# A change to a kernel

A Trainium2 kernel in raw Bass. Each change is traced through the code before it is run; then its result is given, and at the end why.

## The inputs

From the reference program:

~~~python
kernel_name = 'mk_xattn_seq_d4_seqx_r8_3a2d96'
~~~

The reference program's inputs, by name, type and shape:

~~~text
x: float32 [8, 100, 128]
ctx_1024: float32 [8, 1444, 128]
mask_Bx1xSxS2_bf0: bool [8, 1, 100, 1444]
L0_xattn_wq: float32 [128, 128]
L0_xattn_wk: float32 [128, 128]
L0_xattn_wv: float32 [128, 128]
L0_xattn_wo: float32 [128, 128]
L0_xattn_bo: float32 [128]
L0_xattn_gq: float32 [128]
L0_xattn_gkv: float32 [128]
L1_xattn_Wq: float32 [128, 128]
L1_xattn_bq: float32 [128]
L1_xattn_Wk: float32 [128, 128]
L1_xattn_bk: float32 [128]
L1_xattn_Wv: float32 [128, 128]
L1_xattn_bv: float32 [128]
L1_xattn_Wo: float32 [128, 128]
L1_xattn_bo: float32 [128]
L1_xattn_gamma: float32 [128]
L1_xattn_beta: float32 [128]
L2_xattn_Wq: float32 [128, 128]
L2_xattn_bq: float32 [128]
L2_xattn_Wk: float32 [128, 128]
L2_xattn_bk: float32 [128]
L2_xattn_Wv: float32 [128, 128]
L2_xattn_bv: float32 [128]
L2_xattn_W1: float32 [512, 128]
L2_xattn_b1: float32 [512]
L2_xattn_W2: float32 [128, 512]
L2_xattn_b2: float32 [128]
L2_xattn_ln_g: float32 [128]
L2_xattn_ln_b: float32 [128]
L3_xattn_Wq: float32 [128, 128]
L3_xattn_bq: float32 [128]
L3_xattn_Wk: float32 [128, 128]
L3_xattn_bk: float32 [128]
L3_xattn_Wv: float32 [128, 128]
L3_xattn_bv: float32 [128]
L3_xattn_ln_gamma: float32 [128]
L3_xattn_ln_beta: float32 [128]
~~~

## The kernel

This version passes the check below. Parts that the changes do not touch are left out, as marked.

~~~python
from contextlib import ExitStack
import numpy as np
import concourse.bass as bass
from concourse import mybir
F32 = mybir.dt.float32
F16 = mybir.dt.float16
BF16 = mybir.dt.bfloat16
U8 = mybir.dt.uint8
I32 = mybir.dt.int32
ALU = mybir.AluOpType
ACT = mybir.ActivationFunctionType
AX = mybir.AxisListType.X
B, S, D = 8, 100, 128
KEYS = 1444
H, DH = 16, 8
T, HT = 4, 4
QW = HT * S
FF = 512
NCH = 12
LONG = KEYS - (KEYS // NCH) * NCH
ROWS = [KEYS // NCH + (c < LONG) for c in range(NCH)]
COL = [sum(ROWS[:c]) for c in range(NCH + 1)]
SPANS = [(0, 4, ROWS[0]), (4, NCH, ROWS[4])]
GROUPS = [range(0, 4), range(4, 8), range(8, 12)]
SCALE = float(DH) ** -0.5
MASKED = [-30000.0, -1e30]
VW = 2 * (DH + 1)
PAIRS = H // 2
PR, SR, RING = 10, 3, 4
PARTS = 96
TWO_ONES = float(np.ones(2, np.float16).view(np.float32)[0])
ROW = {n: i for i, n in enumerate(
    ["gq", "bo0", "bv1", "bo1", "g1", "b1", "bv2", "g2", "b2", "ff2", "bv3", "g3", "b3"])}
COLC = {n: i for i, n in enumerate(["gkv", "bk1", "bk2", "bk3", "bq2", "ffb0", "ffb1", "ffb2", "ffb3"])}
NG = [3, 3, 0, 3]
STEPS = [T * NCH, T * NCH, 0, T * NCH]
EPS = [1e-6, 1e-5, 1e-5, 1e-6]
NSTEP = NCH * T
AT = {"ct0": 0, "ct1": 3, "ct2": 6, "O": 7, "k0": 9, "k1": 12, "OT": 13, "k2": 15, "wo": 16, "xT": 17, "q": 19,
      "v0": 22, "v1": 24, "v2": 26, "mk0": 28, "mk1": 30, "mk2": 32, "scale": 30, "mt0": 36, "mt1": 37, "mn": 41}
AT2 = {"cx": 4, "kqv": 7, "s0": 17, "s1": 19, "s2": 21, "s3": 23, "e0": 27, "e1": 28, "e2": 29, "e3": 30,
       "pt0": 31, "pt1": 33, "pt2": 34, "pt3": 35, "a": 42, "o": 44, "out": 45}
AT2_FF = {"out": 0, "scale": 13, "at": 18, "h": 23, "w2": 29}
HOLD = {"smax": 1.6, "k": 3.0, "v": 2.0, "ct": 2.0, "O": 2.8, "q": 2.6, "xT": 1.6, "mt": 2.6, "mn": 1.6, "OT": 1.8,
        "wo": 1.8, "mk": 2.0, "cx": 1.8, "kqv": 3.0, "s": 1.8, "pt": 1.8, "a": 1.8, "o": 3.0, "at": 1.8, "h": 6.0, "w": 1.8,
        "flag": 2.0}
TOGETHER = 4
VALUES_AT = [j // TOGETHER * TOGETHER + TOGETHER + SR - 1 for j in range(NSTEP)]
LEAD = 13
ACC_AT = 3
class Unit:
    def __init__(self, layer, batch):
        self.L, self.batch = layer, batch
        self.par = batch % 2
        self.third = (B * (layer if layer < 2 else 2) + batch) % 3
    def rows_of(self, tile):
        return tile[:, self.batch, :]
def build(nc, ctx_in, ctxT_in, x_in, mask_in, w_qkv, w_o, w_1, w_2, rows_in, cols_in, bq_in, which_in, headmask_in, heads_in,
          ident_in, causal_in, out):
    with ExitStack() as es:
        def sb(name, shape, dt=F32):
            return es.enter_context(nc.sbuf_tensor(name, shape, dt))
        def psum(name, banks=1):
            return es.enter_context(nc.psum_tensor(name, [128, 512 * banks], F32))
        wq = sb("wq", [128, 4, T, PARTS])
        wk = sb("wk", [128, 4, D])
        wv = sb("wv", [128, 4, D])
        wk16 = sb("wk16", [128, 2, 4, D], F16)
        wv16 = sb("wv16", [128, 2, 4, D], F16)
        wo = sb("wo", [128, 2, D])
        w1 = sb("w1", [128, FF])
        w2 = sb("w2", [128, FF // 128, D])
        rows = sb("rows", [S, len(ROW), D])
        cols = sb("cols", [128, len(COLC)])
        bq = sb("bq", [32 + T, 4, PARTS])
        bq16 = sb("bq16", [32 + T, 4, PARTS], F16)
        which = sb("which", [32 + T, QW + 1])
        which16 = sb("which16", [32 + T, QW], F16)
        headmask = sb("headmask", [PARTS, HT + 1])
        headmask16 = sb("headmask16", [PARTS, HT], F16)
        ident = sb("ident", [128, 128])
        ident16 = sb("ident16", [128, 128], F16)
        identb = sb("identb", [128, 128], BF16)
        masked_by = sb("masked_by", [128, 2, 128], BF16)
        causal = sb("causal", [S, S])
        heads = sb("heads", [128, H])
        bq2 = sb("bq2", [128, 1])
        half = sb("half", [128, NCH])
        ones = sb("ones", [128, 1])
        anymask = sb("anymask", [128, B * S * KEYS // 128], U8)
        maskcount = sb("maskcount", [128, 1])
        maskflag = sb("maskflag", [1, 1], I32)
        xall = sb("xall", [S, B, D])
        ssqx = sb("ssqx", [S, B])
        rinvx = sb("rinvx", [S, B])
        mask8 = sb("mask8", [S, KEYS], U8)
        maskb = sb("maskb", [S, KEYS], BF16)
        maskmax = sb("maskmax", [128, 2, NCH, S], BF16)
        maskexp = sb("maskexp", [128, 2, NCH, S], BF16)
        nat = sb("nat", [128, NCH, D])
        sq = sb("sq", [128, NCH, D])
        ssq = sb("ssq", [128, NCH])
        rinv = sb("rinv", [128, NCH])
        ctf = sb("ctf", [128, KEYS])
        ct = sb("ct", [128, 2, 2, KEYS], F16)
        kp = sb("kp", [128, 2, KEYS], F16)
        krep = sb("krep", [PARTS + 1, 2, T, KEYS], F16)
        vx = sb("vx", [128, 2, NCH * PAIRS, VW])
        xT = sb("xT", [128, S])
        qh = sb("qh", [PARTS, T, S], F16)
        qs = sb("qs", [PARTS, T, S], F16)
        qx = sb("qx", [PARTS + 1, 3, T, HT, S], F16)
        mx = sb("mx", [128, 2, T * QW], F16)
        mneg = sb("mneg", [S, H], F16)
        mrow = sb("mrow", [H, S], F16)
        probs = sb("probs", [128, PR, QW])
        osb = sb("osb", [128, QW])
        osum = sb("osum", [S, 2, H])
        oatt = sb("oatt", [S, 2, D])
        oT = sb("oT", [128, S])
        y = sb("y", [S, 2, D])
        squared = sb("squared", [S, 2, D])
        mv = sb("mv", [S, 2, 2])
        vare = sb("vare", [S, 2])
        rstd = sb("rstd", [S, 2])
        xn = sb("xn", [S, 2, D])
        cx2 = sb("cx2", [128, 2, S])
        k2 = sb("k2", [128, 2, S])
        v2 = sb("v2", [S, H, DH + 1])
        kq16 = sb("kq16", [128, 2, 2, S], F16)
        kbd2 = sb("kbd2", [128, 2, H, S], F16)
        heads16 = sb("heads16", [128, H], F16)
        osb2 = sb("osb2", [128, QW])
        sc2 = sb("sc2", [S, H, S])
        max2 = sb("max2", [S, H])
        pT2 = sb("pT2", [S, H, S])
        att2 = sb("att2", [S, D])
        aT2 = sb("aT2", [128, S])
        hT = sb("hT", [128, FF // 128, S])
        outsb = sb("outsb", [S, D])
        kept = nc.dram_tensor("kept", (2, 128, 2, KEYS), F16, kind="Internal").ap()
        sexp = [psum(f"sexp{i}") for i in range(SR)]
        acc = psum("acc")
        ring = [psum(f"ring{i}") for i in range(RING)]
        G = NG
        one, no2 = [1, 1, 0, 1], [1, 1, 0, 0]
        PER = {
            "ctx_loaded": [32, 16, 0, 16], "row_power": [1, 0, 0, 0], "ctx_normal": [1, 0, 0, 0],
            "ct_filled": [3, 0, 0, 0], "ct_read": [3, 0, 0, 0], "ct_high": G, "ct_low": G, "k_filled": G, "k_high": G, "k_lo": G,
            "xT_filled": one, "xT_ready": one, "q_filled": one, "q_high": one,
            "q_parts": one, "q_spread": one, "v_filled": G, "v_ready": G,
            "mask_loaded": [0, 16, 0, 0], "mask_copied": [0, 3, 0, 0], "mk_filled": [0, 3, 0, 0],
            "mask_ready": [0, 3, 0, 0], "maskexp_in": [0, 32, 0, 0],
            "smax_ready": STEPS, "smax_used": STEPS, "mt_filled": [2, 2, 0, 2],
            "m_ready": [2, 2, 0, 2], "mn_filled": one, "mrow_ready": one, "mrow_in": [16, 16, 0, 16],
            "sexp_ready": STEPS, "probs_ready": STEPS, "pv_done": STEPS,
            "acc_copied": one, "o_filled": one, "o_read": one, "o_normal": [0, 1, 0, 0], "oT_filled": no2,
            "oT_ready": no2, "wo_filled": no2, "wo_read": no2,
            "var_ready": [0, 1, 0, 1], "rstd_ready": [0, 1, 0, 1], "x_next": no2, "out_ready": [0, 0, 0, 1],
            "out_sent": [0, 0, 0, 16],
            "own_power": [1, 0, 0, 0], "squares_ready": [1, 0, 0, 0], "own_o": [1, 1, 0, 3], "own_y": [0, 1, 0, 0],
            "own_ln": [0, 4, 0, 4], "own_rinv": [1, 0, 0, 0],
        }
        for g in range(3):
            PER[f"krep_in{g}"] = [16 * 3 * bool(n) for n in NG]
            PER[f"k_kept{g}"] = [16 * bool(n) for n in NG]
        for name, per in {"cx2_in": 16, "cx2_filled": 1, "cx2_read": 1, "kqv2_filled": 1, "kqv2_read": 1,
                          "kq2_high": 1, "kq2_low": 1, "kbd2_ready": 1, "s2_filled": 4, "s2_read": 4, "max2_ready": 4, "less2_ready": 4,
                          "exp2_ready": 4, "pt2_filled": 4, "pt2_read": 4, "a2_filled": 1, "a2_read": 1, "o2_filled": 1, "o2_read": 1,
                          "var2_ready": 1, "rstd2_ready": 1, "att2_ready": 1, "at2_filled": 1, "at2_read": 1,
                          "h2_filled": 1, "h2_read": 4, "w2_filled": 1, "w2_read": 1, "x2_next": 1, "own_2": 7}.items():
            PER[name] = [0, 0, per, 0]
        setup_names = ["const_in", "pool_ready", "ones_ready", "acc_zero", "wk_ready", "x_ready", "rest_ready", "x_power", "x_root", "setup",
                       "mask_in_all", "mask_counted", "flag_filled", "flag_ready"]
        sem = {name: es.enter_context(nc.semaphore(name)) for name in list(PER) + setup_names}
        READ = {"xT": ("xT_ready", 1), "q": ("q_parts", 1), "mn": ("mrow_ready", 1), "O": ("o_read", 1),
                "mt0": ("m_ready", 1), "mt1": ("m_ready", 2), "OT": ("oT_ready", 1), "wo": ("wo_read", 1), "cx2": ("cx2_read", 1), "kqv2": ("kqv2_read", 1),
                "a2": ("a2_read", 1), "o2": ("o2_read", 1), "at2": ("at2_read", 1), "h2": ("h2_read", 4), "w2": ("w2_read", 1)}
        for t in range(T):
            READ[f"s2{t}"] = ("s2_read", t + 1)
            READ[f"pt2{t}"] = ("pt2_read", t + 1)
        for g in range(3):
            READ[f"ct{g}"] = ("ct_read", g + 1)
            READ[f"k{g}"] = ("k_lo", g + 1)
            READ[f"v{g}"] = ("v_ready", g + 1)
            READ[f"mk{g}"] = ("mask_ready", g + 1)
        def at(name, u, k):
            return sem[name], max(B * sum(PER[name][:u.L]) + PER[name][u.L] * u.batch + k, 0)
        def groups():
            return [(list(g), COL[g[0]], COL[g[-1] + 1] - COL[g[0]], ROWS[g[0]]) for g in GROUPS]
        def chunk(c):
            return COL[c], ROWS[c]
        def tile_of(j):
            return divmod(j, T)
        def max_tile(s, j):
            u, i = (s.top, j + LEAD) if j + LEAD < NSTEP else (s.prep, j + LEAD - NSTEP)
            return (u, i) if u is not None else None
        def other_products(s, n, j):
            prep, top, post = s.prep, s.top, s.post
            uses = []
            for g in range(3):
                if prep is not None and prep.L == 0 and j == AT[f"ct{g}"]:
                    uses.append((f"ct{g}", prep))
                if prep is not None and j == AT[f"k{g}"]:
                    uses.append((f"k{g}", prep))
                if prep is not None and prep.L == 1 and j == AT[f"mk{g}"]:
                    uses.append((f"mk{g}", prep))
                if top is not None and j == AT[f"v{g}"]:
                    uses.append((f"v{g}", top))
            for use, u in (("O", post), ("OT", post), ("wo", post), ("xT", prep), ("q", prep), ("mt0", top), ("mt1", top),
                           ("mn", top)):
                if u is not None and j == AT[use] and not (use in ("OT", "wo") and u.L == 3):
                    uses.append((use, u))
            if s.att2 is not None:
                for use, name in (("cx2", "cx"), ("kqv2", "kqv"), ("s20", "s0"), ("pt20", "pt0"), ("s21", "s1"), ("pt21", "pt1"),
                                  ("s22", "s2"), ("pt22", "pt2"), ("s23", "s3"), ("pt23", "pt3")):
                    if j == AT2[name]:
                        uses.append((use, s.att2))
                if j == AT2["a"]:
                    uses.append(("a2", s.att2))
                if j == AT2["o"]:
                    uses.append(("o2", s.att2))
            if s.ff2 is not None:
                for use, name in (("at2", "at"), ("h2", "h"), ("w2", "w2")):
                    if j == AT2_FF[name]:
                        uses.append((use, s.ff2))
            if n == FLAG_STAGE and j == NSTEP - 1:
                uses.append(("flag", None))
            return uses
        class Stage:
            def __init__(self, ahead=None, load=None, prep=None, top=None, exp=None, post=None):
                self.load, self.prep, self.top, self.exp, self.post = load, prep, top, exp, post
                self.att2, self.ff2 = [Unit(2, u.batch) if u is not None and u.L == 3 else None
                                       for u in (ahead, load)]
        def stage_of(n, units):
            def unit(i):
                return units[i] if 0 <= i < len(units) else None
            return Stage(unit(n + 4) if n >= 0 else None, unit(n + 3), unit(n + 2), unit(n + 1), unit(n), unit(n - 1))
        def pipeline(units, run, first=-3, last=None):
            n = first
            last = len(units) if last is None else last
            while n <= last:
                run(stage_of(n, units), n)
                n += 1
        SLOT = {}
        def key(use, u):
            return (use, u.L, u.batch) if u is not None else use
        free_at = [0.0] * RING
        def place(s, n):
            for j in range(NSTEP):
                m = max_tile(s, j)
                uses = [(f"smax{m[1]}", m[0])] if m is not None else []
                for i, (use, u) in enumerate(uses + other_products(s, n, j)):
                    slot = min(range(RING), key=lambda k: free_at[k])
                    SLOT[key(use, u)] = slot
                    now = max(NSTEP * n + j + 0.25 * i, free_at[slot])
                    free_at[slot] = now + HOLD[use.rstrip("0123456789")]
        def bank(use, u):
            return ring[SLOT[key(use, u)]]
        held = [None] * RING
        def await_read(pe, i):
            if held[i] is None:
                return
            use, u = held[i]
            if use == "flag":
                pe.wait_ge(sem["flag_ready"], 1)
            elif use[:4] == "smax":
                pe.wait_ge(*at("smax_used", u, int(use[4:]) + 1))
            else:
                pe.wait_ge(*at(READ[use][0], u, READ[use][1]))
        UNITS = [Unit(layer, b) for layer in (0, 1, 3) for b in range(B)]
        FLAG_STAGE = 0
        MASK_STAGES = B - 2, 2 * B - 1
# ... lines 274 to 277 left out
            def batch_of(array, u):
                size = int(np.prod(array.shape[1:]))
                flat = array.rearrange(" ".join("abcd"[:len(array.shape)]) + " -> (" + " ".join(
                    "abcd"[:len(array.shape)]) + ")")
                return flat[u.batch * size:u.batch * size + size]
            def load(u):
                src = batch_of(ctx_in, u)
                sp.wait_ge(*at("ct_filled", u, 0))
                full = KEYS // NCH
                sp.dma_start(nat[0:full, :, :], src[0:full * NCH * D].rearrange("(p c d) -> p c d", c=NCH, d=D)
                             ).then_inc(sem["ctx_loaded"], 16)
                sp.dma_start(nat[full:full + 1, 0:LONG, :], src[full * NCH * D:KEYS * D].rearrange("(b c d) -> b c d", b=1, d=D)
                             ).then_inc(sem["ctx_loaded"], 16)
            def load_transposed(u, before):
                sp.wait_ge(*at("ct_low", before, 3))
                sp.dma_start(ctf[:, :], ctxT_in[u.batch]).then_inc(sem["ctx_loaded"], 16)
            def load2(u):
                sp.wait_ge(*at("kqv2_filled", u, 0))
                sp.dma_start(cx2[:, 0, :], ctxT_in[u.batch, :, 0:S]).then_inc(sem["cx2_in"], 16)
            def keep_keys(u, g):
                _, c0, n, _ = groups()[g]
                sp.wait_ge(*at("k_lo", u, g + 1))
                sp.wait_ge(*at(f"krep_in{g}", u, PER[f"krep_in{g}"][u.L] * -1))
                sp.dma_start(kept[u.par, :, :, c0:c0 + n], kp[:, :, c0:c0 + n]).then_inc(sem[f"k_kept{g}"], 16)
            def replicate(u, g, before, steps):
                _, c0, n, _ = groups()[g]
                sp.wait_ge(*at(f"k_kept{g}", u, 16))
                if before is not None:
                    sp.wait_ge(*at("sexp_ready", before, steps))
                for j, part in enumerate((0, 0, 1)):
                    sp.dma_start(krep[32 * j:32 * j + 32, u.par, :, c0:c0 + n],
                                 kept[u.par, :, part, c0:c0 + n].rearrange("(t r) n -> r t n", t=T)
                                 ).then_inc(sem[f"krep_in{g}"], 16)
            def mask_copies(u, before):
                sp.wait_ge(*at("sexp_ready", before, 1))
                sp.wait_ge(*at("mask_ready", u, 3))
                full = KEYS // NCH
                sp.dma_start(maskexp[0:full, u.par, :, :], maskmax[0:full, u.par, :, :]
                             ).then_inc(sem["maskexp_in"], 16)
                sp.dma_start(maskexp[full:full + 1, u.par, 0:LONG, :], maskmax[full:full + 1, u.par, 0:LONG, :]
                             ).then_inc(sem["maskexp_in"], 16)
            def maximum_row(u):
                sp.wait_ge(*at("mrow_ready", u, 1))
                sp.dma_start(qx[PARTS:PARTS + 1, u.third, :, :, :].rearrange("o t f s -> o (t f) s"), mrow[:, :]
                             ).then_inc(sem["mrow_in"], 16)
            def store(u):
                dst = batch_of(out, u)
                count = at("out_ready", u, 1)
                sp.wait_ge(*count)
                sp.dma_start(dst.rearrange("(s d) -> s d", d=D), outsb[:, :]
                             ).then_inc(sem["out_sent"], 16)
# ... lines 329 to 366 left out
            def run(s, n):
                stage(s, n)
                if n == -3:
                    load_constants()
                    sp.dma_start(anymask[:, :], mask_in.rearrange("b o s k -> (b o s k)").rearrange(
                        "(p n) -> p n", p=128)).then_inc(sem["mask_in_all"], 16)
# ... lines 373 to 376 left out
            def context(u, g, before):
                _, c0, n, _ = groups()[g]
                pool.wait_ge(*(at("ct_read", u, g + 1) if u.L == 0 else at("ctx_loaded", u, 16)))
                if g == 0 and before is not None:
                    pool.wait_ge(*at("v_filled", before, 3))
                pool.tensor_copy(ct[:, u.par, 0, c0:c0 + n], ctf[:, c0:c0 + n]).then_inc(sem["ct_high"], 1)
                pool.wait_ge(*at("ct_high", u, g + 1))
                pool.tensor_tensor(ct[:, u.par, 1, c0:c0 + n], ctf[:, c0:c0 + n], ct[:, u.par, 0, c0:c0 + n], ALU.subtract
                                   ).then_inc(sem["ct_low"], 1)
            def root(u):
                k, names = (1, ("var2_ready", "rstd2_ready")) if u.L == 2 else (0, ("var_ready", "rstd_ready"))
                pool.wait_ge(*at(names[0], u, 1))
                pool.tensor_tensor(rstd[:, k:k + 1], vare[:, k:k + 1], half[0:S, 0:1], ALU.pow).then_inc(sem[names[1]], 1)
# ... lines 390 to 399 left out
            def less_maximum(u, t):
                h = slice(HT * t, HT * t + HT)
                pool.wait_ge(*at("max2_ready", u, t + 1))
                pool.tensor_tensor(sc2[:, h, :], sc2[:, h, :], max2[:, h].unsqueeze(2).broadcast_to([S, HT, S]), ALU.add
                                   ).then_inc(sem["less2_ready"], 1)
            def spread(u, before):
                if before is not None:
                    pool.wait_ge(*at("sexp_ready", before, NSTEP))
                pool.wait_ge(*at("q_parts", u, 1))
                for t in range(T):
                    last = pool.tensor_tensor(qx[0:PARTS, u.third, t, :, :],
                                              qs[:, t, :].unsqueeze(1).broadcast_to([PARTS, HT, S]),
                                              headmask16[:, :].unsqueeze(2).broadcast_to([PARTS, HT, S]), ALU.mult)
                last.then_inc(sem["q_spread"], 1)
            def squares(u):
                pool.wait_ge(*at("ctx_loaded", u, 32))
                for c0, c1, r in SPANS:
                    last = pool.tensor_tensor(sq[0:r, c0:c1, :], nat[0:r, c0:c1, :], nat[0:r, c0:c1, :], ALU.mult)
                last.then_inc(sem["squares_ready"], 1)
# ... lines 419 to 461 left out
        def grouped(run, out, w, x, **flags):
            for g in range(0, out.shape[0], 32):
                m = min(32, out.shape[0] - g)
                last = run(out[g:g + m], w[:, g:g + m], x, **flags)
            return last
        @block.tensor
        def _(pe):
            def begin(use, u):
                slot = SLOT[key(use, u)]
                await_read(pe, slot)
                held[slot] = (use, u)
                return ring[slot]
            def context(u, g):
                if g == 0:
                    pe.wait_ge(*at("ctx_normal", u, 1))
                ps = begin(f"ct{g}", u)
                chunks, c0, _, r = groups()[g]
                for c in chunks:
                    to = chunk(c)[0] - c0
                    last = pe.transpose(ps[:, to:to + r], nat[0:r, c, :], ident[0:r, 0:r])
                last.then_inc(sem["ct_filled"], 1)
# ... lines 483 to 515 left out
            def inputs(u):
                if u is UNITS[0]:
                    pe.wait_ge(sem["x_ready"], 1)
                if u.L == 1:
                    pe.wait_ge(*at("x_next", Unit(0, u.batch), 1))
                if u.L == 3:
                    pe.wait_ge(*at("x2_next", Unit(2, u.batch), 1))
                ps = begin("xT", u)
                grouped(pe.matmul, ps[:, 0:S], u.rows_of(xall), ident[0:S, 0:S], start=True, stop=True).then_inc(sem["xT_filled"], 1)
# ... lines 525 to 536 left out
            def add_mask(ps, tile, which, c, r):
                return grouped(pe.matmul, ps.rearrange("p (h s) -> p h s", h=HT), masked_by[0:r, which, 0:r],
                               tile[0:r, c, :].unsqueeze(1).broadcast_to([r, HT, S]), start=False, stop=True,
                               skip_group_check=True)
            def columns(c):
                return ROWS[c] if c % 4 == 3 else 128
# ... lines 543 to 558 left out
                last.then_inc(sem["smax_ready"], 1)
            def maxima(u, i):
                n = chunk(0)[1]
                pe.wait_ge(*at("smax_used", u, NSTEP))
                ps = begin(f"mt{i}", u)
                for t in range(T):
# ... lines 565 to 569 left out
            def maximum_rows(u):
                pe.wait_ge(*at("m_ready", u, 2))
                ps = begin("mn", u)
                pe.transpose(ps[0:H, :].bitcast(F16)[:, 0:S], mneg[:, :], ident16[0:S, 0:S]
                             ).then_inc(sem["mn_filled"], 1)
            def exp_product(u, j, masks):
                c, t = tile_of(j)
                c0, r = chunk(c)
                if j == 0:
# ... lines 579 to 581 left out
                    if u.L == 1:
                        pe.wait_ge(*at("maskexp_in", u, 32))
                pe.wait_ge(*at("probs_ready", u, j - SR + 1))
                ps = sexp[j % SR]
                n = columns(c)
                last = grouped(pe.matmul, ps[0:n, 0:QW], krep[:, u.par, t, c0:c0 + n],
# ... lines 588 to 592 left out
            def values(u, j):
                c, t = tile_of(j)
                r = chunk(c)[1]
                if j == 0:
# ... lines 597 to 599 left out
                    pe.wait_ge(*at("acc_copied", u, 0))
                if VALUES_AT[j] >= NSTEP and j % TOGETHER == 0:
                    pe.wait_ge(*at("probs_ready", u, j + TOGETHER))
                for p in range(2):
                    q, side = 2 * (t % 2) + p, t // 2
                    last = pe.matmul(acc[32 * q:32 * q + VW, 2 * S * side:2 * S * side + 2 * S],
                                     vx[0:r, u.par, PAIRS * c + 2 * t + p, :],
                                     probs[0:r, j % PR, 2 * S * p:2 * S * p + 2 * S],
                                     start=(c == 0 and side == 0), stop=(c == NCH - 1), skip_group_check=True)
                last.then_inc(sem["pv_done"], 1)
            def output(u):
                pe.wait_ge(*at("acc_copied", u, 1))
                ps = begin("O", u)
                for t in range(T):
                    last = pe.transpose(ps[0:S, 128 * t:128 * t + 128], osb[:, S * t:S * t + S], ident[:, :])
                last.then_inc(sem["o_filled"], 1)
            def output_back(u):
                pe.wait_ge(*at("o_normal" if u.L else "o_read", u, 1))
                ps = begin("OT", u)
                grouped(pe.matmul, ps[:, 0:S], oatt[:, 0, :], ident[0:S, 0:S], start=True, stop=True).then_inc(sem["oT_filled"], 1)
            def project(u):
                pe.wait_ge(*at("oT_ready", u, 1))
                ps = begin("wo", u)
                grouped(pe.matmul, ps[0:S, 0:D], oT[:, :], wo[:, u.L, :], start=True, stop=True).then_inc(sem["wo_filled"], 1)
            def context_input2(u):
                pe.wait_ge(*at("x_next", Unit(1, u.batch), 1))
                ps = begin("cx2", u)
                grouped(pe.matmul, ps[:, 0:S], u.rows_of(xall), ident[0:S, 0:S], start=True, stop=True).then_inc(sem["cx2_filled"], 1)
            def keys_queries_values2(u):
                pe.wait_ge(*at("cx2_read", u, 1))
                pe.wait_ge(*at("cx2_in", u, 16))
                ps = begin("kqv2", u)
                grouped(pe.matmul, ps[:, 0:S], wk[:, 2, :], cx2[:, 0, :], start=True, stop=True)
                for t in range(T):
                    pe.matmul(ps[32 * t:32 * t + 32, S:2 * S], wq[:, 2, t, 0:32], cx2[:, 1, :], start=True, stop=True)
                grouped(pe.matmul, ps[0:S, 2 * S:2 * S + D], cx2[:, 0, :], wv[:, 2, :], start=True, stop=True
                        ).then_inc(sem["kqv2_filled"], 1)
# ... lines 637 to 645 left out
            def transposed2(u, t):
                pe.wait_ge(*at("exp2_ready", u, t + 1))
                ps = begin(f"pt2{t}", u)
                for h in range(HT):
                    last = pe.transpose(ps[0:S, S * h:S * h + S], sc2[:, HT * t + h, :], ident[0:S, 0:S])
                last.then_inc(sem["pt2_filled"], 1)
# ... lines 652 to 662 left out
            def output2(u):
                pe.wait_ge(*at("a2_read", u, 1))
                ps = begin("o2", u)
                for t in range(T):
                    last = pe.transpose(ps[0:S, 128 * t:128 * t + 128], osb2[:, S * t:S * t + S], ident[:, :])
                last.then_inc(sem["o2_filled"], 1)
            def attention_back2(u):
                pe.wait_ge(*at("att2_ready", u, 1))
                ps = begin("at2", u)
                grouped(pe.matmul, ps[:, 0:S], att2[:, :], ident[0:S, 0:S], start=True, stop=True).then_inc(sem["at2_filled"], 1)
            def hidden2(u):
                pe.wait_ge(*at("at2_read", u, 1))
                ps = begin("h2", u)
                for j in range(FF // 128):
                    last = grouped(pe.matmul, ps[:, S * j:S * j + S], w1[:, 128 * j:128 * j + 128], aT2[:, :], start=True,
                                   stop=True)
                last.then_inc(sem["h2_filled"], 1)
            def feed_forward2(u):
                pe.wait_ge(*at("h2_read", u, FF // 128))
                ps = begin("w2", u)
                for j in range(FF // 128):
                    last = grouped(pe.matmul, ps[0:S, 0:D], hT[:, j, :], w2[:, j, :], start=(j == 0), stop=(j == FF // 128 - 1),
                                   skip_group_check=True)
                last.then_inc(sem["w2_filled"], 1)
# ... lines 687 to 708 left out
            def flag_sum():
                pe.wait_ge(sem["mask_counted"], 1)
                ps = begin("flag", None)
                pe.matmul(ps[0:1, 0:1], maskcount[:, :], ones[:, :], start=True, stop=True
                          ).then_inc(sem["flag_filled"], 1)
# ... lines 714 to 752 left out
                        flag_sum()
            pe.wait_ge(sem["const_in"], 16 * 15)
            pipeline(UNITS, stage, last=MASK_STAGES[0] - 1)
            flag = pe.value_load(maskflag[0:1, 0:1])
            before = list(held)
            with pe.If(flag != 0):
                pipeline(UNITS, lambda s, n: stage(s, n, masks=True), *MASK_STAGES)
            held[:] = before
            with pe.Else():
                pipeline(UNITS, stage, *MASK_STAGES)
            pipeline(UNITS, stage, first=MASK_STAGES[1] + 1)
            held[:] = [None] * RING
        @block.scalar
        def _(act):
            def context(u, g, before):
                _, c0, n, _ = groups()[g]
                act.wait_ge(*at("ct_filled", u, g + 1))
                if g == 0 and before is not None:
                    act.wait_ge(*at("ct_low", before, 3))
                act.mul(ctf[:, c0:c0 + n], bank(f"ct{g}", u)[:, 0:n], cols[:, COLC["gkv"]:COLC["gkv"] + 1]
                        ).then_inc(sem["ct_read"], 1)
            def keys(u, g):
                _, c0, n, _ = groups()[g]
                if g == 0:
                    for i in range(3):
                        act.wait_ge(*at(f"k_kept{i}", u, 0))
                act.wait_ge(*at("k_filled", u, g + 1))
                dst, src = kp[:, 0, c0:c0 + n], bank(f"k{g}", u)[:, 0:n]
                bk = COLC[f"bk{u.L}"] if u.L else 0
                op = act.activation(dst, src, ACT.Identity, bias=cols[:, bk:bk + 1]) if u.L else act.copy(dst, src)
                op.then_inc(sem["k_high"], 1)
            def vals(u, g):
                chunks, _, _, r = groups()[g]
                if u is UNITS[0]:
                    act.wait_ge(sem["pool_ready"], 6)
                act.wait_ge(*at("v_filled", u, g + 1))
                a0, a1 = PAIRS * chunks[0], PAIRS * (chunks[-1] + 1)
                act.copy(vx[0:r, u.par, a0:a1, :].rearrange("p a (f e) -> p a f e", f=2)[:, :, :, 0:DH],
                         bank(f"v{g}", u)[0:r, 0:2 * DH * (a1 - a0)].rearrange("p (a f d) -> p a f d", f=2, d=DH)
                         ).then_inc(sem["v_ready"], 1)
            def mask_bytes(u, g):
                _, c0, n, _ = groups()[g]
                if g == 0:
                    act.wait_ge(*at("mask_loaded", u, 16))
                act.copy(maskb[:, c0:c0 + n], mask8[:, c0:c0 + n]).then_inc(sem["mask_copied"], 1)
            def mask(u, g):
                c0, r = GROUPS[g][0], ROWS[GROUPS[g][0]]
                act.wait_ge(*at("mk_filled", u, g + 1))
                act.copy(maskmax[0:r, u.par, c0:c0 + 4, :], bank(f"mk{g}", u)[0:r, :].bitcast(BF16)[:, 0:4 * S].rearrange(
                    "p (c s) -> p c s", c=4)).then_inc(sem["mask_ready"], 1)
            def inputs(u):
                act.wait_ge(*at("xT_filled", u, 1))
                act.copy(xT[:, :], bank("xT", u)[:, 0:S]).then_inc(sem["xT_ready"], 1)
            def queries(u):
                act.wait_ge(*at("q_filled", u, 1))
                act.wait_ge(*at("q_parts", u, 0))
                act.copy(qh[:, :, :], bank("q", u)[0:PARTS, 0:T * S].rearrange("p (t s) -> p t s", t=T)).then_inc(sem["q_high"], 1)
            def maximum_rows(u):
                act.wait_ge(*at("mn_filled", u, 1))
                act.wait_ge(*at("mrow_in", u, 0))
                act.copy(mrow[:, :], bank("mn", u)[0:H, :].bitcast(F16)[:, 0:S]).then_inc(sem["mrow_ready"], 1)
            def exps(u, j):
                r = chunk(j // T)[1]
                act.wait_ge(*at("pv_done", u, j - PR + 1))
                act.wait_ge(*at("sexp_ready", u, j + 1))
                act.activation(probs[0:r, j % PR, :], sexp[j % SR][0:r, 0:QW], ACT.Exp).then_inc(sem["probs_ready"], 1)
            def accumulated(u):
                act.wait_ge(*at("pv_done", u, STEPS[u.L]))
                act.copy(osb[:, :], acc[:, 0:QW]).then_inc(sem["acc_copied"], 1)
            def output_back(u):
                act.wait_ge(*at("oT_filled", u, 1))
                act.copy(oT[:, :], bank("OT", u)[:, 0:S]).then_inc(sem["oT_ready"], 1)
            def layer2(s, j):
                u = s.att2
                if u is not None:
                    if j == AT2["cx"]:
                        act.wait_ge(*at("cx2_filled", u, 1))
                        act.copy(cx2[:, 1, :], bank("cx2", u)[:, 0:S]).then_inc(sem["cx2_read"], 1)
                    if j == AT2["kqv"]:
                        act.wait_ge(*at("kqv2_filled", u, 1))
                        act.activation(k2[:, 0, :], bank("kqv2", u)[:, 0:S], ACT.Identity, bias=cols[:, COLC["bk2"]:COLC["bk2"] + 1])
                        act.activation(k2[:, 1, :], bank("kqv2", u)[:, S:2 * S], ACT.Identity, bias=bq2[:, :])
                        act.copy(v2[:, :, 0:DH], bank("kqv2", u)[0:S, 2 * S:2 * S + D].rearrange("s (h d) -> s h d", d=DH)
                                 ).then_inc(sem["kqv2_read"], 1)
                    for t in range(T):
                        if t == 0 and j == AT2["a"] + 1:
                            act.wait_ge(*at("a2_filled", u, 1))
                            act.copy(osb2[:, :], bank("a2", u)[:, 0:QW]).then_inc(sem["a2_read"], 1)
                        if j == AT2[f"e{t}"]:
                            h = slice(HT * t, HT * t + HT)
                            act.wait_ge(*at("less2_ready", u, t + 1))
                            act.activation(sc2[:, h, :], sc2[:, h, :], ACT.Exp).then_inc(sem["exp2_ready"], 1)
                        if j == AT2[f"pt{t}"]:
                            act.wait_ge(*at("pt2_filled", u, t + 1))
                            act.copy(pT2[:, HT * t:HT * t + HT, :].rearrange("p h s -> p (h s)"), bank(f"pt2{t}", u)[0:S, 0:QW]
                                     ).then_inc(sem["pt2_read"], 1)
                u = s.ff2
                if u is not None:
                    if j == AT2_FF["at"]:
                        act.wait_ge(*at("at2_filled", u, 1))
                        act.copy(aT2[:, :], bank("at2", u)[:, 0:S]).then_inc(sem["at2_read"], 1)
                    if j == AT2_FF["h"]:
                        act.wait_ge(*at("h2_filled", u, 1))
                        for i in range(FF // 128):
                            k = COLC["ffb0"] + i
                            act.activation(hT[:, i, :], bank("h2", u)[:, S * i:S * i + S], ACT.Gelu, bias=cols[:, k:k + 1]
                                           ).then_inc(sem["h2_read"], 1)
            def stage(s, n):
                for j in range(NSTEP):
                    if s.exp is not None:
                        exps(s.exp, j)
                    if s.post is not None and j == ACC_AT:
                        accumulated(s.post)
                    for g in range(3):
                        if s.prep is not None and s.prep.L == 0 and j == AT[f"ct{g}"]:
                            context(s.prep, g, s.top)
                        if s.prep is not None and j == AT[f"k{g}"]:
                            keys(s.prep, g)
                        if s.prep is not None and s.prep.L == 1 and j == AT[f"mk{g}"]:
                            mask(s.prep, g)
                        if s.top is not None and j == AT[f"v{g}"]:
                            vals(s.top, g)
                    if s.post is not None and s.post.L < 3 and j == AT["OT"]:
                        output_back(s.post)
                    if s.prep is not None and j == AT["xT"]:
                        inputs(s.prep)
                    if s.prep is not None and j == AT["q"]:
                        queries(s.prep)
                    for g in range(3):
                        if s.prep is not None and s.prep.L == 1 and j == AT[f"mk{g}"] - 4:
                            mask_bytes(s.prep, g)
                    layer2(s, j)
                    if n == FLAG_STAGE - 1 and j == AT["v2"] + 1:
                        act.wait_ge(sem["mask_in_all"], 16)
                        act.activation(anymask[:, :], anymask[:, :], ACT.Copy, accum_out=maskcount[:, :]
                                       ).then_inc(sem["mask_counted"], 1)
                    if s.top is not None and j == AT["mn"]:
                        maximum_rows(s.top)
                    if n == FLAG_STAGE and j == NSTEP - 1:
                        act.wait_ge(sem["flag_filled"], 1)
                        act.copy(maskflag[:, :], bank("flag", None)[0:1, 0:1]).then_inc(sem["flag_ready"], 1)
            act.wait_ge(sem["const_in"], 16 * 15)
            pipeline(UNITS, stage)
        @block.vector
        def _(dve):
            counted = {}
            def own(name, u, op):
                k = (name, u.L, u.batch)
                counted[k] = counted.get(k, 0) + 1
                assert counted[k] <= PER[name][u.L]
                op.then_inc(sem[name], 1)
            def settled(name, u):
                dve.wait_ge(*at(name, u, counted[name, u.L, u.batch]))
            def power(u, part):
                if part == 0:
                    dve.wait_ge(*at("squares_ready", u, 1))
                c0, c1, r = SPANS[part]
                op = dve.tensor_reduce(ssq[0:r, c0:c1], sq[0:r, c0:c1, :], AX, ALU.add)
                if part == 1:
                    own("own_power", u, op)
                    settled("own_power", u)
                    for c0, c1, r in SPANS:
                        op = dve.tensor_scalar(ssq[0:r, c0:c1], ssq[0:r, c0:c1], 1.0 / D, EPS[0], ALU.mult, ALU.add)
                    op.then_inc(sem["row_power"], 1)
            def keys(u, g):
                _, c0, n, _ = groups()[g]
                dve.wait_ge(*at("k_high", u, g + 1))
                bk = COLC[f"bk{u.L}"] if u.L else 0
                dst, src, high = kp[:, 1, c0:c0 + n], bank(f"k{g}", u)[:, 0:n], kp[:, 0, c0:c0 + n]
                if u.L:
                    op = dve.scalar_tensor_tensor(out=dst, in0=src, scalar=cols[:, bk:bk + 1], in1=high, op0=ALU.add,
                                                  op1=ALU.subtract)
                else:
                    op = dve.tensor_tensor(dst, src, high, ALU.subtract)
                op.then_inc(sem["k_lo"], 1)
            def queries(u):
                dve.wait_ge(*at("q_high", u, 1))
                dve.wait_ge(*at("q_spread", u, 0))
                dve.scalar_tensor_tensor(out=qs[:, :, :], in0=qh[:, :, :], scalar=headmask[:, HT:HT + 1],
                                         in1=bank("q", u)[0:PARTS, 0:T * S].rearrange("p (t s) -> p t s", t=T),
                                         op0=ALU.mult, op1=ALU.add).then_inc(sem["q_parts"], 1)
            def maximum(u, i):
                c, t = divmod(i, T)
                r = chunk(c)[1]
                dve.wait_ge(*at("smax_ready", u, i + 1))
                src, dst = bank(f"smax{i}", u)[0:r, 0:QW], mx[0:r, u.par, QW * t:QW * t + QW]
                if c == 0:
                    op = dve.tensor_copy(dst, src)
                else:
                    op = dve.tensor_tensor(dst, src, dst, ALU.max)
                op.then_inc(sem["smax_used"], 1)
            def maxima(u, i):
                dve.wait_ge(*at("mt_filled", u, i + 1))
                dve.tensor_reduce(mneg[:, 8 * i:8 * i + 8], bank(f"mt{i}", u)[0:S, :].bitcast(F16).rearrange(
                    "s (h n) -> s h n", h=8)[:, :, 0:chunk(0)[1]], AX, ALU.max, negate=True).then_inc(sem["m_ready"], 1)
            def centre(u, src, ready, part):
                k, own_name, done = (1, "own_2", "var2_ready") if u.L == 2 else (0, "own_ln", "var_ready")
                settled(ready if part == 0 else own_name, u)
                if part == 0:
                    own(own_name, u, dve.tensor_reduce(mv[:, k, 0:1], src, AX, ALU.add))
                if part == 1:
                    own(own_name, u, dve.scalar_tensor_tensor(out=xn[:, k, :], in0=mv[:, k, 0:1].broadcast_to([S, D]),
                                                              scalar=-1.0 / D, in1=src, op0=ALU.mult, op1=ALU.add))
                if part == 2:
                    own(own_name, u, dve.tensor_tensor_reduce(squared[:, k, :], xn[:, k, :], xn[:, k, :], 1.0, 0.0, ALU.mult,
                                                              ALU.add, mv[:, k, 1:2]))
                if part == 3:
                    dve.tensor_scalar(vare[:, k:k + 1], mv[:, k, 1:2], 1.0 / D, EPS[u.L], ALU.mult, ALU.add
                                      ).then_inc(sem[done], 1)
            def scale(u, dst, done, part):
                k, own_name, ready = (1, "own_2", "rstd2_ready") if u.L == 2 else (0, "own_ln", "rstd_ready")
                if part == 0:
                    dve.wait_ge(*at(ready, u, 1))
                    own(own_name, u, dve.scalar_tensor_tensor(out=xn[:, k, :], in0=xn[:, k, :], scalar=rstd[:, k:k + 1],
                                                              in1=rows[:, ROW[f"g{u.L}"], :], op0=ALU.mult, op1=ALU.mult))
                if part == 1:
                    settled(own_name, u)
                    dve.tensor_tensor(dst, xn[:, k, :], rows[:, ROW[f"b{u.L}"], :], ALU.add).then_inc(sem[done], 1)
            def residual(u):
                return u.rows_of(xall)
            def output(u, part):
                o = bank("O", u)[0:S, :].rearrange("s (a f q v) -> s f a q v", a=2, f=2, q=4)
                sums = osum[:, 0, :].rearrange("s (a q f) -> s f a q", a=2, q=4)
                to = oatt[:, 0, :].rearrange("s (a q f d) -> s f a q d", a=2, q=4, f=2)
                if part == 0:
                    dve.wait_ge(*at("o_filled", u, 1))
                    for f in range(2):
                        op = dve.reciprocal(sums[:, f], o[:, f, :, :, (DH + 1) * f + DH])
                    own("own_o", u, op)
                if part == 1:
                    settled("own_o", u)
                    for f in range(2):
                        op = dve.tensor_tensor(to[:, f], o[:, f, :, :, (DH + 1) * f:(DH + 1) * f + DH],
                                               sums[:, f].unsqueeze(3).broadcast_to([S, 2, 4, DH]), ALU.mult)
                    op.then_inc(sem["o_read"], 1)
                if part == 2 and u.L == 1:
                    dve.wait_ge(*at("o_read", u, 1))
                    dve.tensor_tensor(oatt[:, 0, :], oatt[:, 0, :], rows[:, ROW["bv1"], :], ALU.add).then_inc(sem["o_normal"], 1)
                if part == 2 and u.L == 3:
                    dve.wait_ge(*at("o_read", u, 1))
                    own("own_o", u, dve.tensor_tensor(y[:, 0, :], oatt[:, 0, :], rows[:, ROW["bv3"], :], ALU.add))
                if part == 3 and u.L == 3:
                    settled("own_o", u)
                    own("own_o", u, dve.tensor_tensor(y[:, 0, :], y[:, 0, :], residual(u), ALU.add))
            def projected(u, part):
                if part == 0:
                    dve.wait_ge(*at("wo_filled", u, 1))
                    dve.tensor_tensor(y[:, 0, :], bank("wo", u)[0:S, 0:D], rows[:, ROW[f"bo{u.L}"], :], ALU.add
                                      ).then_inc(sem["wo_read"], 1)
                if part == 1 and u.L == 0:
                    dve.wait_ge(*at("wo_read", u, 1))
                    dve.tensor_tensor(residual(u), y[:, 0, :], residual(u), ALU.add).then_inc(sem["x_next"], 1)
                if part == 1 and u.L == 1:
                    dve.wait_ge(*at("wo_read", u, 1))
                    own("own_y", u, dve.tensor_tensor(y[:, 0, :], y[:, 0, :], residual(u), ALU.add))
            def causal2(u, t):
                dve.wait_ge(*at("s2_filled", u, t + 1))
                dve.tensor_tensor(sc2[:, HT * t:HT * t + HT, :], bank(f"s2{t}", u)[0:S, 0:QW].rearrange("p (h s) -> p h s", h=HT),
                                  causal[:, :].unsqueeze(1).broadcast_to([S, HT, S]), ALU.add).then_inc(sem["s2_read"], 1)
            def maximum2(u, t):
                dve.wait_ge(*at("s2_read", u, t + 1))
                dve.tensor_reduce(max2[:, HT * t:HT * t + HT], sc2[:, HT * t:HT * t + HT, :], AX, ALU.max, negate=True
                                  ).then_inc(sem["max2_ready"], 1)
            def output2(u, part):
                o = bank("o2", u)[0:S, :].rearrange("s (a f q v) -> s f a q v", a=2, f=2, q=4)
                sums = osum[:, 1, :].rearrange("s (a q f) -> s f a q", a=2, q=4)
                to = oatt[:, 1, :].rearrange("s (a q f d) -> s f a q d", a=2, q=4, f=2)
                if part == 0:
                    dve.wait_ge(*at("o2_filled", u, 1))
                    for f in range(2):
                        op = dve.reciprocal(sums[:, f], o[:, f, :, :, (DH + 1) * f + DH])
                    own("own_2", u, op)
                if part == 1:
                    settled("own_2", u)
                    for f in range(2):
                        op = dve.tensor_tensor(to[:, f], o[:, f, :, :, (DH + 1) * f:(DH + 1) * f + DH],
                                               sums[:, f].unsqueeze(3).broadcast_to([S, 2, 4, DH]), ALU.mult)
                    op.then_inc(sem["o2_read"], 1)
                if part == 2:
                    dve.wait_ge(*at("o2_read", u, 1))
                    own("own_2", u, dve.tensor_tensor(y[:, 1, :], oatt[:, 1, :], rows[:, ROW["bv2"], :], ALU.add))
                if part == 3:
                    settled("own_2", u)
                    own("own_2", u, dve.tensor_tensor(y[:, 1, :], y[:, 1, :], residual(u), ALU.add))
            def feed_forward2(u, part):
                if part == 0:
                    dve.wait_ge(*at("w2_filled", u, 1))
                    dve.tensor_tensor(y[:, 1, :], bank("w2", u)[0:S, 0:D], rows[:, ROW["ff2"], :], ALU.add
                                      ).then_inc(sem["w2_read"], 1)
                if part == 1:
                    dve.wait_ge(*at("w2_read", u, 1))
                    dve.tensor_tensor(residual(u), y[:, 1, :], att2[:, :], ALU.add).then_inc(sem["x2_next"], 1)
            def layer2(s, j):
                u = s.att2
                if u is not None:
                    for t in range(T):
                        if j == AT2[f"s{t}"]:
                            causal2(u, t)
                        if j == AT2[f"s{t}"] + 1:
                            maximum2(u, t)
                    for part in range(2):
                        if j == AT2["out"] + part:
                            output2(u, part)
                u = s.ff2
                if u is not None:
                    for part in range(4):
                        if part > 1 and j == AT2_FF["out"] + part:
                            output2(u, part)
                        if j == AT2_FF["out"] + 4 + part:
                            centre(u, y[:, 1, :], "own_2", part)
                    for part in range(2):
                        if j == AT2_FF["scale"] + part:
                            scale(u, att2[:, :], "att2_ready", part)
                        if j == AT2_FF["w2"] + 1 + part:
                            feed_forward2(u, part)
            def stage(s, n):
                for j in range(NSTEP):
                    m = max_tile(s, j)
                    if m is not None:
                        maximum(*m)
                    u = s.post
                    if u is not None:
                        for part in range(4):
                            if j == AT["O"] + 1 + part:
                                output(u, part)
                            if u.L == 3 and j == AT["O"] + 5 + part:
                                centre(u, y[:, 0, :], "own_o", part)
                            if u.L == 1 and j == AT["wo"] + 3 + part:
                                centre(u, y[:, 0, :], "own_y", part)
                        for part in range(2):
                            if u.L < 3 and j == AT["wo"] + 1 + part:
                                projected(u, part)
                            if u.L == 1 and j == AT["scale"] + part:
                                scale(u, residual(u), "x_next", part)
                            if u.L == 3 and j == AT["scale"] + part:
                                if part == 1:
                                    dve.wait_ge(*at("out_sent", u, 0))
                                scale(u, outsb[:, :], "out_ready", part)
                    for g in range(3):
                        if s.prep is not None and j == AT[f"k{g}"] + 1:
                            keys(s.prep, g)
                    if s.prep is not None and j == AT["q"]:
                        queries(s.prep)
                    for part in range(2):
                        if s.load is not None and s.load.L == 0 and j == AT["v2"] + 3 + 3 * part:
                            power(s.load, part)
                    for i in range(2):
                        if s.top is not None and j == AT[f"mt{i}"]:
                            maxima(s.top, i)
                    layer2(s, j)
            steps = [0]
            def step(op):
                steps[0] += 1
                op.then_inc(sem["setup"], 1)
                dve.wait_ge(sem["setup"], steps[0])
            dve.memset(krep[PARTS:PARTS + 1, :, :, :].rearrange("o a t k -> o (a t k)").bitcast(F32), TWO_ONES
                       ).then_inc(sem["ones_ready"], 1)
            dve.memset(acc[:, :], 0.0).then_inc(sem["acc_zero"], 1)
            pipeline(UNITS, stage, last=-3)
            dve.wait_ge(sem["const_in"], 16 * 15)
            def split(w, high, low):
                step(dve.tensor_copy(high, w))
                return dve.tensor_tensor(low, w, high, ALU.subtract)
            split(wk[:, :, :], wk16[:, 0], wk16[:, 1]).then_inc(sem["wk_ready"], 1)
            sqx = kbd2[0:S, :, :, :].rearrange("s a h k -> s (a h k)").bitcast(F32)[:, 0:B * D].rearrange("s (b d) -> s b d", d=D)
            step(dve.tensor_tensor(sqx, xall[:, :, :], xall[:, :, :], ALU.mult))
            step(dve.tensor_reduce(ssqx[:, :], sqx, AX, ALU.add))
            dve.tensor_scalar(ssqx[:, :], ssqx[:, :], 1.0 / D, EPS[0], ALU.mult, ALU.add).then_inc(sem["x_power"], 1)
            dve.tensor_scalar(wq[:, :, :, :], wq[:, :, :, :], SCALE, None, ALU.mult)
            dve.tensor_copy(headmask16[:, :], headmask[:, 0:HT])
            step(dve.tensor_scalar(bq[:, :, :], bq[:, :, :], SCALE, None, ALU.mult))
# ... lines 1124 to 1141 left out
def kernel(**inputs):
# ... lines 1143 to 1148 left out
    def copies(w):
        parts = w.reshape(w.shape[:-1] + (T, 1, 32))
        return np.concatenate([parts] * 3, axis=-2).reshape(w.shape[:-1] + (T, PARTS))
# ... lines 1152 to 1163 left out
    which = np.zeros((32 + T, QW + 1), np.float32)
# ... lines 1165 to 1183 left out
    for name, value in arrays.items():
        arrays[name] = np.ascontiguousarray(value)
        args.append(nc.dram_tensor(f"in_{name}", value.shape, U8 if name == "mask" else F32, kind="ExternalInput").ap())
    out = nc.dram_tensor("out_0", (B, S, D), F32, kind="ExternalOutput").ap()
# ... lines 1188 to 1191 left out
~~~

## The check

Each version is built for the chip and then run in the instruction-level simulator with its race detector on. The run must end, and the outputs must be finite and agree with the reference within bounds. A version can fail by a data race, a semaphore race, a deadlock, NaN or inf, wrong values, a read of memory that it has not written, or a refusal by the build. The simulator fills memory that was never written with NaN and refuses most reads of bytes that still belong to an earlier tile.

## Change 1, to the kernel above

~~~diff
--- before.py
+++ after.py
@@ -26,7 +26,7 @@
 MASKED = [-30000.0, -1e30]
 VW = 2 * (DH + 1)
 PAIRS = H // 2
-PR, SR, RING = 10, 3, 4
+PR, SR, RING = 10, 2, 5
 PARTS = 96
 TWO_ONES = float(np.ones(2, np.float16).view(np.float32)[0])
 ROW = {n: i for i, n in enumerate(
@@ -44,7 +44,7 @@
 HOLD = {"smax": 1.6, "k": 3.0, "v": 2.0, "ct": 2.0, "O": 2.8, "q": 2.6, "xT": 1.6, "mt": 2.6, "mn": 1.6, "OT": 1.8,
         "wo": 1.8, "mk": 2.0, "cx": 1.8, "kqv": 3.0, "s": 1.8, "pt": 1.8, "a": 1.8, "o": 3.0, "at": 1.8, "h": 6.0, "w": 1.8,
         "flag": 2.0}
-TOGETHER = 4
+TOGETHER = 2
 VALUES_AT = [j // TOGETHER * TOGETHER + TOGETHER + SR - 1 for j in range(NSTEP)]
 LEAD = 13
 ACC_AT = 3
@@ -935,6 +935,8 @@
                 c, t = divmod(i, T)
                 r = chunk(c)[1]
                 dve.wait_ge(*at("smax_ready", u, i + 1))
+                if c > 0:
+                    dve.wait_ge(*at("smax_used", u, i - T + 1))
                 src, dst = bank(f"smax{i}", u)[0:r, 0:QW], mx[0:r, u.par, QW * t:QW * t + QW]
                 if c == 0:
                     op = dve.tensor_copy(dst, src)
~~~

### Trace

1. Hunks, in order.
   - `PR, SR, RING = 10, 2, 5`: PSUM lists `sexp` (3 to 2 banks) and `ring` (4 to 5), the modulus in `sexp[j % SR]`, the wait `j - SR + 1`, and the slots from `place`.
   - `TOGETHER = 2`: `VALUES_AT`, hence when `values` is issued, and its tail wait.
   - `maximum`: a DVE wait on `smax_used` when `c > 0`, guarding `mx`.

2. PSUM space. Each `psum` call takes 512 F32, one 2 KiB bank. 2 `sexp` + 1 `acc` + 5 `ring` = 8, the same total as 3 + 1 + 4. It fits exactly.

3. Is a `sexp` bank rewritten before ACT reads it? `pe.wait_ge(*at("probs_ready", u, j - SR + 1))` is now j-1. At j=2, bank 0 was last used by tile 0 and the wait is 1. At j=25, bank 1 held tile 23 and the wait is 24. At j=47, bank 1 held tile 45 and the wait is 46. At j=0 of the next unit the wait is base-1; bank 0 held tile 46, whose count is base-1, since 48 is even. Closed.

4. Does `values` read `probs` too early? `VALUES_AT[j]` = j//2*2 + 3. Tiles 0,1 go at step 3, where `exp_product(3)` has waited for 2; tiles 22,23 at step 25, wait 24; tiles 44,45 at step 47, wait 46. Tiles 46,47 get 49, so the tail wait `j + TOGETHER` = 48 applies. The issuing lines in the PE stage are left out. The former numbers (tile 3 at step 6, wait 4) need the exp product first in a step, and the new numbers need that same order.

5. Is `probs` overwritten early? `act.wait_ge(*at("pv_done", u, j - PR + 1))` with PR=10: slot 0 at j=10 waits for 1, at j=47 for 38. At j=0 of a new unit the wait is base-9: slot 0 was last tile 40, count 41, while base-9 is 39. Slot 0 is covered only if tile 40's count is reached, so check: the new unit restarts at slot 0 although 48 % 10 = 8. Old tile 40 needs pv_done 41, and the wait gives 39. Is it ordered otherwise? ACT also waits `sexp_ready` for new j=0, incremented by PE after `values` 44,45 at step 47. In-order matmul completion, as the Trainium skill's TensorE page states, gives pv_done 46. New j=6 and j=7 overwrite old slots 46 and 47; their `sexp_ready` follows the step-1 values. New j=1..5 overwrite old 41..45, all issued by step 47. Closed by `act.wait_ge(*at("sexp_ready", u, j + 1))`.

6. Accumulator hand-over. Old tiles 46,47 are issued at step 1 of the next stage. ACT's `accumulated` at `ACC_AT` = 3 follows `exps(3)` and waits for pv_done 48. PE's new `values(0)` at step 3 waits `acc_copied(u, 0)`. Cycle? `exps(3)` needs `sexp_ready` 4, issued by `exp_product(3)` before `values(0)`; pv_done 48 was issued at step 1. No cycle. The start flags still run t=0,1 then t=2,3, so the side 0 clear precedes side 1 in each quadrant.

7. Can ACT's ring of 10 stall PE? `exps(19)` needs pv_done 10, that is tile 9, issued at step 11. The earlier issue only adds slack.

8. Ring slots. `place` takes the slot with least `free_at`; a fifth slot reduces backlog. Late-read uses include O (read at AT+2, hold 2.8), k (AT+1, hold 3.0) and o (44, read 46, hold 3.0). Could an early reuse block PE before DVE reaches its read? That needs every slot busy; two 3.0 holds plus 1.6-long `smax` holds leave room in five. `begin` and `bank` both use `SLOT`, and `await_read` waits on the actual last holder.

9. Did four slots hide an ordering in `mx`? Tile i reads what tile i-4 wrote. With five slots, PE's reuse of a bank need not imply `smax_used` i-3. The Trainium skill warns that a same-engine read-after-write on DVE needs a semaphore. The added wait gives exactly it: i=4 waits 1, i=25 waits 22, i=47 waits 44. The increment comes from `op.then_inc(sem["smax_used"], 1)` on earlier DVE operations, units in order (`top` 13..47, then `prep` 0..12), so it cannot block for ever. For c=0, `mx` readers are the `mt` transposes, earlier on PE than this `smax_ready`.

10. Other DVE chains: `sc2` waits `s2_read`, `y` waits `wo_read`, `w2_read`, `own_y`, `own_o` or `own_2`, `xn` uses `settled`. ACT's `osb` rewrite follows pv_done 48, after the preceding unit's O transposes on PE. None rests on ring depth.

11. Weighing. No fault found. The riskiest access is the `mx` read four tiles back, closed by `dve.wait_ge(*at("smax_used", u, i - T + 1))`; next is the `probs` wrap of step 5, closed by `sexp_ready`. The left-out stage lines leave some doubt. The forecast is a pass.

Verdict before the run: it passes the check (chance of passing: 84 in 100).

### Result

The version passed the check. It also gave the right result on a Trainium2 chip.

## Why change 1 passed

A near version failed with a data race:

~~~text
RaceCondition: Single-core race (core 0)
READ(mx) without proper synchronization with prior op WRITE(mx) which is DVE instruction #39, but this READ is only synchronized with DVE instructions through #38.
Prior Instruction I-36083 : DVE TensorCopy wait:S[smax_ready]>=3 out=[dt.float16@mx_set+800:[[3200, 121], [1, 400]]] in=[dt.float32@ring1_set:[[512, 121], [1, 400]]]  update:S[smax_used]++1
Current Instruction I-36091 : DVE TensorTensor wait:S[smax_ready]>=7 out=[dt.float16@mx_set+800:[[3200, 121], [1, 400]]] in=[dt.float32@ring0_set:[[512, 121], [1, 400]], dt.float16@mx_set+800:[[3200, 121], [1, 400]]] op=AluOpType.max  update:S[smax_used]++1
~~~

From that version to this one:

~~~diff
--- before.py
+++ after.py
@@ -936,4 +936,6 @@
                 r = chunk(c)[1]
                 dve.wait_ge(*at("smax_ready", u, i + 1))
+                if c > 0:
+                    dve.wait_ge(*at("smax_used", u, i - T + 1))
                 src, dst = bank(f"smax{i}", u)[0:r, 0:QW], mx[0:r, u.par, QW * t:QW * t + QW]
                 if c == 0:
~~~

Each DVE `maximum(u, i)` with `c > 0` reads the `mx` columns that tile i-4 wrote, so it needs `smax_used` at i-3. `smax_ready` alone says only that PE filled the bank. With `RING` at 4, a run of consecutive smax tiles reuses the bank of tile i-4. PE's `await_read` then waits for `smax_used` i-3 before filling it, and `smax_ready` passes that order on. With five banks the reused bank can be that of tile i-5, and then only i-4 is implied.

The near version lacked the added wait. Its message shows tile 6 (`smax_ready` >= 7) reading `mx_set+800`, written by tile 2 (`smax_ready` >= 3). The order reached DVE instruction #38 and #39 was needed, one short. The message does not print tile 1.

The line `dve.wait_ge(*at("smax_used", u, i - T + 1))` asks for 6-4+1 = 3, which is tile 2's own increment. The deciding rule is the message's: a DVE read must be synchronized with the earlier DVE write. The Trainium skill also asks for a semaphore on a same-engine read-after-write, but measured that one intervening DVE op removes the stale read. Here at least tiles 3, 4 and 5 lie between, so stale data on a chip from the near version is unlikely; no chip run of it is shown.

The trace in hindsight. The forecast was right. Step 9 decided it: four banks had ordered the `mx` chain, five need not, and the added wait restores `smax_used` i-3. Its values recount as 1, 22 and 44 for tiles 4, 25 and 47. Steps 4, 5 and 6 rested on the order inside the PE stage, whose lines are left out. Step 8 was a guess: it weighed 3.0 holds without the `"h": 6.0` entry and did not run `place`. The pass settles these doubts in the simulator, and the chip run gave the right result once.

To carry over. When a buffer ring gains a bank, check every same-engine read-after-write chain whose distance equals the old depth, since the wait for bank reuse may have been its only ordering.
